# A change to a kernel

A Trainium2 kernel in Tile. Each change is traced through the code before it is run; then its result is given, and at the end why.

## The inputs

From the reference program:

~~~python
kernel_name = 'mk_decoder_preln_d2_seqx_r4_bdb4b0'
~~~

The reference program's inputs, by name, type and shape:

~~~text
x: float32 [32, 128, 256]
ctx_1024: float32 [32, 128, 256]
L0_attn_Wq: float32 [256, 256]
L0_attn_bq: float32 [256]
L0_attn_Wk: float32 [256, 256]
L0_attn_bk: float32 [256]
L0_attn_Wv: float32 [256, 256]
L0_attn_bv: float32 [256]
L0_xattn_W_Q: float32 [16, 256, 16]
L0_xattn_W_K: float32 [16, 256, 16]
L0_xattn_W_V: float32 [16, 256, 16]
L0_xattn_g_w: float32 [256, 256]
L0_xattn_g_b: float32 [256]
L0_xattn_out_w: float32 [256, 256]
L0_xattn_out_b: float32 [256]
L0_ffn_Wg: float32 [256, 8]
L0_ffn_W1: float32 [8, 256, 512]
L0_ffn_W2: float32 [8, 256, 512]
L0_ffn_W3: float32 [8, 512, 256]
L1_attn_omega_proj_w: float32 [2016, 256]
L1_attn_omega_proj_b: float32 [2016]
L1_attn_omega_out_w: float32 [256, 64]
L1_attn_omega_out_b: float32 [256]
L1_attn_vq_proj_in_w: float32 [64, 256]
L1_attn_vq_proj_in_b: float32 [64]
L1_attn_vq_proj_out_w: float32 [256, 64]
L1_attn_vq_proj_out_b: float32 [256]
L1_attn_codebook: float32 [64, 64]
L1_attn_omega_mix: float32 []
L1_attn_vq_mix: float32 []
L1_attn_norm_w: float32 [256]
L1_xattn_Wq: float32 [256, 256]
L1_xattn_bq: float32 [256]
L1_xattn_Wk: float32 [256, 16]
L1_xattn_bk: float32 [16]
L1_xattn_Wv: float32 [256, 16]
L1_xattn_bv: float32 [16]
L1_ffn_routing_W: float32 [8, 256]
L1_ffn_expert_bias: float32 [8]
L1_ffn_sW1: float32 [256, 128]
L1_ffn_sb1: float32 [128]
L1_ffn_sW2: float32 [128, 256]
L1_ffn_sb2: float32 [256]
L1_ffn_rW1: float32 [8, 256, 128]
L1_ffn_rb1: float32 [8, 128]
L1_ffn_rW2: float32 [8, 128, 256]
L1_ffn_rb2: float32 [8, 256]
~~~

## The kernel

This version passes the check below. Parts that the changes do not touch are left out, as marked.

~~~python
from contextlib import ExitStack
import concourse.bass as bass
from concourse import mybir
from concourse._compat import with_exitstack
from concourse.masks import make_identity
F32 = mybir.dt.float32
I32 = mybir.dt.int32
AF = mybir.ActivationFunctionType
ALU = mybir.AluOpType
AX = mybir.AxisListType
P = 128
B = 32
D = 256
NC = D // P
GB = 4
NG = B // GB
GT = GB * P
H = 16
HD = 16
E = 8
FF0 = 512
NF0 = FF0 // P
OM = 64
NBLK = 2 * B + E - 1
NX = 2 * NC * FF0 + NF0 * D
NREG = 12
REGION = (B + 1) * P
W = D + 2
# ... lines 29 to 39 left out
WB = dict(q=(0, 256), k=(256, 256), v=(512, 272), kr=(784, 128), g=(912, 256), o=(1168, 256))
N_WB = 1424
class K:
    def __init__(self, ctx, tc, ins, out):
        self.ctx, self.tc, self.nc, self.ins, self.out = ctx, tc, tc.nc, ins, out
        nc = self.nc
        self.const = const = ctx.enter_context(tc.tile_pool(name="const", bufs=1))
        self.ps = ctx.enter_context(
            tc.tile_pool(name="ps", bufs=4, space=bass.MemoryType.PSUM)
        )
        self.lnp = ctx.enter_context(tc.tile_pool(name="ln", bufs=2))
        self.n = 0
        self.x = [const.tile([P, GB, D], F32, name=f"x{g}", tag=f"x{g}") for g in range(NG)]
        self.load_x(0)
        self.rows = self.load("rows", [1, N_ROWS1])
        self.cols = self.load("cols", [P, N_COLS])
        self.ident = const.tile([P, P], F32, name="ident", tag="ident")
        make_identity(nc, self.ident)
        self.ones = const.tile([1, P], F32, name="ones", tag="ones")
# ... lines 59 to 65 stand in the diff
        ]
        self.vp = [
            const.tile([P, GB, 2 * HD], F32, name=f"vp{g}", tag=f"vp{g}") for g in range(NG)
# ... lines 69 to 72 left out
    def load(self, name, shape):
        t = self.const.tile(shape, F32, name=f"w_{name}", tag=f"w_{name}")
        self.nc.sync.dma_start(out=t, in_=self.ins[name])
        return t
    def load_x(self, g):
        src = self.ins["x"].rearrange("b p d -> p b d")
        self.nc.sync.dma_start(out=self.x[g], in_=src[:, g * GB : (g + 1) * GB, :])
    def load_rest(self):
# ... lines 81 to 87 stand in the diff
        self.wE = self.load("wE", [P, NC, 2 * D])
        self.wr1 = self.load("wr1", [P, NC, E])
        self.rw1 = self.load("rw1", [P, E, NC, P])
# ... lines 91 to 97 stand in the diff
        o, n = ROWS[name]
        if o < N_ROWS1:
            return self.rows[0:1, o : o + n]
# ... lines 101 to 107 left out
    def bank(self, shape, tag="m"):
        self.n += 1
        return self.ps.tile(shape, F32, name=f"ps{self.n}", tag=tag)
# ... lines 111 to 114 left out
    def project(self, out, xT, w, i, bias=None):
        for c in range(NC):
            self.nc.tensor.matmul(
                out, lhsT=xT[:, c, i * P : (i + 1) * P], rhs=w(c),
                start=c == 0, stop=c == NC - 1 and bias is None,
            )
        if bias is not None:
            self.bias_mm(out, bias)
    def stats(self, g):
        nc = self.nc
        x = self.x[g]
        st = self.lnp.tile([P, GB, 6], F32, name="ln_st")
        mv = self.lnp.tile([P, GB, 2], F32, name="ln_mv")
        ve = self.lnp.tile([P, GB], F32, name="ln_ve")
        rs = self.lnp.tile([P, GB], F32, name="ln_rs")
        for i in range(GB):
            nc.vector.bn_stats(st[:, i, :], x[:, i, :])
            nc.vector.bn_aggr(mv[:, i, :], st[:, i, :])
# ... lines 133 to 138 stand in the diff
            inst = self.nc.vector.tensor_scalar(
                h[:, i, 0:D], self.x[g][:, i, :], mv[:, i, 0:1], rs[:, i : i + 1], ALU.subtract, ALU.mult
            ).ins
            self.order(inst, behind)
        return h
    def order(self, inst, behind):
        if behind is not None:
            self.tc.add_manual_dep(
                inst, behind.name,
                mybir.DependencyInfo(mybir.DependencyClass.NoSync, mybir.DependencyReason.DATA),
# ... lines 149 to 179 stand in the diff
        self.k, self.nc, self.name, self.p1, self.p2 = k, nc, name, p1, p2
        self.tri = self.tile([P, P], "tri")
        nc.sync.dma_start(out=self.tri, in_=k.ins["before"])
        consts = self.tile([P, E + NBLK + 2 * B + 1], "consts")
        nc.sync.dma_start(out=consts, in_=k.ins["cconst"])
        o = [0, E, E + NBLK, E + NBLK + B, E + NBLK + B + 1, E + NBLK + 2 * B + 1]
        self.region, self.blocks, self.starts, self.part, self.tok = (
            consts[:, a:b] for a, b in zip(o, o[1:])
        )
        self.ones = self.tile([P, P], "ones")
        nc.vector.memset(self.ones, 1.0)
        self.cum = self.tile([P, B + 1, E], "cum")
# ... lines 192 to 198 stand in the diff
        nc.vector.memset(empty[:, D:], -1.0)
        for e in range(E):
            to = self.xs[e * REGION : (e + 1) * REGION, :].rearrange("(n p) w -> p n w", p=P)
            nc.sync.dma_start(out=to, in_=empty.unsqueeze(1).to_broadcast([P, REGION // P, W]))
        self.ys = pd.tile([(NBLK + 2 * B) * P, D], F32, name=f"{name}_ys", tag=f"{name}_ys")
    def tile(self, shape, name, dtype=F32):
        return self.p1.tile(shape, dtype, name=f"{self.name}_{name}", tag=f"{self.name}_{name}")
    def work(self, shape, name, dtype=F32):
# ... lines 207 to 226 stand in the diff
        self.both = self.work([P, GB, E], "both")
        nc.vector.tensor_add(self.both, self.sel[0], self.sel[1])
        for i in range(GB):
            b = g * GB + i
            nc.vector.tensor_add(self.cum[:, b + 1, :], self.cum[:, b, :], self.both[:, i, :])
        return top
    def scatter(self, table, key, src, rows):
        inst = self.nc.gpsimd.indirect_dma_start(
            out=table, out_offset=bass.IndirectOffsetOnAxis(ap=rows, axis=0), in_=src, in_offset=None,
        ).ins
        key = f"{self.name}_{key}"
        self.k.tc.declare_no_dep(inst, group=key, reason="every row that is read is written once")
        self.k.tc.add_to_no_dep_group(key, inst)
        return inst
    def place(self, g, h):
        nc = self.nc
        pp = self.k.bank([P, GB, E])
        nc.tensor.matmul(pp, lhsT=self.tri, rhs=self.both, start=True, stop=False)
        nc.tensor.matmul(pp, lhsT=self.ones, rhs=self.cum[:, g * GB : (g + 1) * GB, :], start=False, stop=True)
        at = self.work([P, GB, E], "at")
        nc.vector.tensor_add(at, pp, self.region.unsqueeze(1).to_broadcast([P, GB, E]))
        m = self.work([P, GB, E], "m")
        self.rows = []
        for n in range(2):
            nc.vector.tensor_mul(m, self.sel[n], at)
            row = self.work([P, GB], f"row{n}")
            nc.vector.tensor_reduce(row, m, AX.X, ALU.add)
            rowi = self.work([P, GB], f"rowi{n}", I32)
            nc.vector.tensor_copy(rowi, row)
            self.rows.append(rowi)
    def store(self, h, i, behind=None):
# ... lines 258 to 263 stand in the diff
        nc.tensor.matmul(pn, lhsT=self.ones, rhs=self.cum[:, B, :], start=True, stop=True)
        count = self.tile([P, E], "count")
        nc.vector.tensor_copy(count, pn)
        need = self.tile([P, E, B], "need")
        nc.vector.tensor_tensor(
            need, count.unsqueeze(2).to_broadcast([P, E, B]),
            self.starts.unsqueeze(1).to_broadcast([P, E, B]), ALU.is_gt,
        )
        nb = self.tile([P, E], "nb")
# ... lines 273 to 277 left out
        M = E - 1
        over = lambda v: v.unsqueeze(1).to_broadcast([P, NBLK, M])
# ... lines 280 to 302 left out
    def load_regs(self, b0):
        why = "counts of tokens, held to the table's range by min and max on the chip"
        n = min(NREG, NBLK - b0)
        load = self.nc.values_load_multi_w_load_instructions
# ... lines 307 to 310 left out
        _, rs = load(
# ... lines 312 to 320 left out
    def address(self, j, xb):
# ... lines 322 to 325 left out
        to = self.work([P, 1], "toi", I32)
# ... lines 327 to 330 left out
    def collect(self, g, yg):
        n = GB * 2 * P
        src = self.ys[NBLK * P + g * n : NBLK * P + (g + 1) * n, :].rearrange("(i p n) d -> p i n d", p=P, n=2)
        self.nc.sync.dma_start(out=yg, in_=src)
# ... lines 335 to 341 stand in the diff
    def __init__(self, k, g, pool):
        self.k, self.g, self.pool = k, g, pool
        self.disp = k.disp
        self.stats = k.stats(g)
    def tile(self, shape, name, **kw):
        return self.pool.tile(shape, F32, name=f"{self.name}_{name}", **kw)
    def norm(self, behind=None):
        self.h = self.tile([P, GB, W], "h", bufs=2)
        self.k.normed(self.g, self.h, self.stats, behind)
# ... lines 351 to 366 stand in the diff
        gs = slice(g * GB, (g + 1) * GB)
# ... lines 368 to 421 stand in the diff
        for c in range(NC):
# ... lines 423 to 445 stand in the diff
        tc.tile_pool(name="a1", bufs=1) as p1,
        tc.tile_pool(name="a2", bufs=2) as p2,
    ):
        wA = p1.tile([P, NC, 3 * D], F32, name="a_w")
        nc.scalar.dma_start(out=wA, in_=k.ins["wA"])
        k.load_rest()
        later()
        for g in range(NG):
            h = k.layernorm(g)
            hT = k.transposed(p2.tile([P, NC, GT], F32, name="a_hT"), h)
            soft = {}
            for what, w0 in (("k", D), ("v", 2 * D)):
                e = p2.tile([P, NC, GB, P], F32, name=f"a_e{what}")
                rs = p2.tile([P, NC, GB], F32, name=f"a_rs{what}")
# ... lines 460 to 477 left out
            ek, rk = soft["k"]
            ev, rv = soft["v"]
            nc.vector.tensor_scalar_mul(rk, rk, 1.0 / 16.0)
            eq = p2.tile([P, GB, D], F32, name="a_eq")
# ... lines 482 to 497 left out
            for c in range(NC):
                pt = k.bank([P, GB, P])
# ... lines 500 to 508 left out
            for i2 in range(GB // 2):
                pt = k.bank([P, 2, D])
# ... lines 511 to 544 left out
def stage_b(k, p1):
    nc, tc = k.nc, k.tc
    PR = H // 2
    with (
        tc.tile_pool(name="b2", bufs=2) as p2,
        tc.tile_pool(name="b3", bufs=3) as p3,
        tc.tile_pool(name="c2", bufs=1) as pc,
    ):
        trig, decay, ob = k.trig, k.decay, k.ob
# ... lines 554 to 577 left out
            def norm(self, behind=None):
                self.h = k.normed(self.g, k.lnp.tile([P, GB, D], F32, name="h"), self.stats, behind)
            def turn(self):
                k.transposed(self.cT, self.c)
                k.transposed(self.hT, self.h)
# ... lines 583 to 601 left out
            def project(self):
                i = self.i
                pqk = k.bank([P, 2 * D])
                k.project(pqk[:, 0:D], self.group.hT, lambda c: k.wb("q", c), i)
                k.project(pqk[:, D : 2 * D], self.group.cT, lambda c: k.wb("k", c), i)
                pv = k.bank([P, D + HD])
                for c in range(NC):
                    nc.tensor.matmul(
                        pv, lhsT=self.group.cT[:, c, i * P : (i + 1) * P], rhs=k.wb("v", c),
                        start=c == 0, stop=False,
                    )
                k.bias_mm(pv[:, D : D + HD], "E_bv")
                ra = p2.tile([P, 2 * D], F32, name="b_ra")
                rb = p2.tile([P, 2 * D], F32, name="b_rb")
                nc.vector.tensor_mul(ra, pqk, cos)
                pairs = pqk.rearrange("p (m two) -> p m two", two=2)
                rb2 = rb.rearrange("p (m two) -> p m two", two=2)
                for u in range(2):
                    nc.vector.tensor_mul(rb2[:, :, u], pairs[:, :, 1 - u], sin2[:, :, u])
                self.qk = p2.tile([P, 2 * D], F32, name="b_qk")
                nc.gpsimd.tensor_tensor(self.qk, ra, rb, ALU.add)
                pairs = pv[:, 0:D].rearrange("p (m s d) -> p m s d", s=2, d=HD)
                for s in range(2):
                    nc.scalar.copy(self.v[:, s, :, s, :], pairs[:, :, s, :])
                nc.scalar.copy(k.vp[self.g][:, i, 0:HD], pv[:, D : D + HD])
            def turn(self):
                pt = k.bank([P, 2, NC, P])
                for s in range(2):
                    for c in range(NC):
                        o = s * D + c * P
                        nc.tensor.transpose(pt[:, s, c, :], self.qk[:, o : o + P], k.ident)
                self.qT = p2.tile([P, NC, P], F32, name="b_qT")
                nc.scalar.copy(self.qT, pt[:, 0])
                self.kT = p2.tile([P, NC, 2, P], F32, name="b_kT")
                for s in range(2):
                    nc.scalar.activation(
                        self.kT[:, :, s, :], pt[:, 1], AF.Copy, scale=k.col("parity", s)
                    )
# ... lines 640 to 667 left out
            def norm(self):
                pt = k.bank([P, D])
                for c in range(NC):
                    nc.tensor.transpose(pt[:, c * P : (c + 1) * P], self.rT[:, c, :], k.ident)
                self.ret = p3.tile([P, H, HD], F32, name="b_ret")
                nc.scalar.copy(self.ret, pt.rearrange("p (h d) -> p h d", d=HD))
                sq = p2.tile([P, H, HD], F32, name="b_sq")
                nc.scalar.activation(sq, self.ret, AF.Square)
                var = p2.tile([P, H], F32, name="b_var")
                nc.vector.tensor_reduce(var, sq, AX.X, ALU.add)
                nc.vector.tensor_scalar(var, var, 1.0 / HD, GN_EPS, ALU.mult, ALU.add)
                rs = p2.tile([P, H], F32, name="b_rs")
                k.rsqrt(rs, var, H)
                self.last = nc.gpsimd.tensor_tensor(
                    self.ret, self.ret, rs.unsqueeze(2).to_broadcast([P, H, HD]), ALU.mult
                ).ins
                xs = k.x[self.g][:, self.i, :]
                k.order(nc.gpsimd.tensor_tensor(xs, xs, ob, ALU.add).ins, self.last)
# ... lines 686 to 752 left out
def stage_c(k):
    nc, tc = k.nc, k.tc
    with (
        tc.tile_pool(name="c1", bufs=1) as p1,
        tc.tile_pool(name="c3", bufs=3) as p3,
    ):
# ... lines 759 to 765 left out
        class Block:
# ... lines 767 to 770 left out
            def turn(self):
                pt = k.bank([P, NC, P])
                for c in range(NC):
                    nc.tensor.transpose(pt[:, c, :], self.xb[:, c * P : (c + 1) * P], k.ident)
                self.xT = p3.tile([P, NC, P], F32, name="c_xT")
                nc.scalar.copy(self.xT, pt)
# ... lines 777 to 788 left out
            def turn_hidden(self):
# ... lines 790 to 792 left out
                self.hid = p3.tile([P, NF0, P], F32, name="c_hid", bufs=2)
                nc.vector.tensor_copy(self.hid, ph)
            def down(self):
                py = k.bank([P, D])
                for f in range(NF0):
                    nc.tensor.matmul(
                        py, lhsT=self.hid[:, f, :], rhs=weights(self.j, 2 * NC * FF0 + f * D, D),
# ... lines 800 to 804 left out
        with tc.manual_schedule(engines={mybir.EngineType.PE, mybir.EngineType.SP}):
# ... lines 806 to 810 left out
            for j in range(NBLK):
                this, nxt, far = (live.get(j + n) for n in range(3))
# ... lines 813 to 823 left out
    with tc.tile_pool(name="cy", bufs=2) as p2:
        for g in range(NG):
            d.collect(g, p2.tile([P, GB, 2, D], F32, name="c_yg"))
def stage_d(k, later):
    nc, tc = k.nc, k.tc
    NE = OM * OM
    with (
        tc.tile_pool(name="d1", bufs=1) as p1,
        ExitStack() as late,
    ):
# ... lines 834 to 845 left out
        with tc.tile_pool(name="dw", bufs=1) as pw:
# ... lines 847 to 883 left out
        p2 = late.enter_context(tc.tile_pool(name="d2", bufs=2))
        G = p1.tile([OM, B, OM], F32, name="d_G")
        NB = 8
        for b8 in range(B // NB):
# ... lines 888 to 899 left out
            nc.vector.tensor_add(
                G[:, bs, :], om[:, bs, :],
                k.ident[0:OM, 0:OM].unsqueeze(1).to_broadcast([OM, NB, OM]),
            )
            nc.vector.scalar_tensor_tensor(G[:, bs, :], m2, -0.5, G[:, bs, :], ALU.mult, ALU.add)
            nc.vector.scalar_tensor_tensor(G[:, bs, :], pc, 1.0 / 6.0, G[:, bs, :], ALU.mult, ALU.add)
        def normalized(v, n, name):
# ... lines 907 to 913 stand in the diff
            nc.vector.tensor_scalar_mul(vn, v, ss)
            return vn
        def flipped(v, n, name):
            pt = k.bank([OM, n])
            nc.tensor.transpose(pt, v, k.ident[0:n, 0:n])
            t = p1.tile([OM, n], F32, name=f"d_t{name}")
            nc.vector.tensor_copy(t, pt)
# ... lines 921 to 936 left out
        nc.vector.tensor_add(sc, sc, w["iota"])
# ... lines 938 to 949 left out
        add = p1.tile([OM, D], F32, name="d_add")
# ... lines 951 to 956 left out
        for g in range(NG):
            y = ys[g]
            pt = k.bank([OM, GB, P])
# ... lines 960 to 973 left out
            ss = p2.tile([P, GB], F32, name="d_ss")
            rs = p2.tile([P, GB], F32, name="d_rs")
            for i2 in range(GB // 2):
                pl = k.bank([P, 2, D], "s")
# ... lines 978 to 994 left out
def stage_e(k):
    nc, tc = k.nc, k.tc
    J = R = 4
    with (
        tc.tile_pool(name="e1", bufs=1) as p1,
        tc.tile_pool(name="e2", bufs=2) as p2,
        tc.tile_pool(name="f1", bufs=2) as pf,
    ):
        pads = []
        for i in range(2):
# ... lines 1005 to 1010 stand in the diff
                self.stats = k.stats(g)
# ... lines 1012 to 1020 stand in the diff
                    nc.tensor.matmul(
                        pq, lhsT=k.wE[:, c, j * P : (j + 1) * P], rhs=self.hT[:, c, :],
                        start=c == 0, stop=c == NC - 1,
                    )
                nc.scalar.activation(self.qT[:, j], pq, AF.Identity, bias=k.col("E_bq", j))
        class Seq:
# ... lines 1027 to 1029 left out
            def largest(self):
                ps = [k.bank([P, J, P], "s") for _ in range(R)]
                for j in range(J):
                    for r in range(R):
                        rows = slice(32 * r, 32 * r + HD)
# ... lines 1035 to 1042 left out
            def less(self):
                pm = k.bank([P, J, P])
                flat = self.pad.rearrange("p m d -> p (m d)")
                for j in range(J):
                    nc.tensor.transpose(pm[:, j, :], flat[:, j * P : (j + 1) * P], k.ident)
                self.qm = p2.tile([P, J, P], F32, name="e_qm")
                self.less_by = nc.vector.tensor_add(self.qm, pm, self.group.qT[:, :, self.i, :]).ins
            def scores(self):
                self.e = p2.tile([P, R, J, P], F32, name="e_e")
                for r in range(R):
# ... lines 1053 to 1059 stand in the diff
                    rows = slice(32 * c, 32 * c + 32)
                    nc.tensor.matmul(
                        po[rows], lhsT=k.vp[self.g][:, self.i, :], rhs=self.e[:, :, :, rows],
                        start=True, stop=True,
# ... lines 1064 to 1066 left out
            def back(self):
                pt = k.bank([P, 4, 4, 32])
# ... lines 1069 to 1074 left out
                nc.vector.reciprocal(rc, pt[:, :, :, HD])
                t = p2.tile([P, D], F32, name="e_t")
                self.last = nc.vector.tensor_mul(
                    t.rearrange("p (c q d) -> p q c d", c=4, q=4), pt[:, :, :, 0:HD],
                    rc.unsqueeze(3).to_broadcast([P, 4, 4, HD]),
                ).ins
                xs = k.x[self.g][:, self.i, :]
# ... lines 1082 to 1092 stand in the diff
                    seqs[b] = Seq(groups[b // GB], b % GB)
# ... lines 1094 to 1110 stand in the diff
                    this.scores()
                if before:
# ... lines 1113 to 1146 stand in the diff
        tc.tile_pool(name="f2", bufs=1) as p1,
        tc.tile_pool(name="f3", bufs=3) as p3,
    ):
        hot = p1.tile([E, NBLK], F32, name="f_hot")
        nc.vector.tensor_scalar(hot, d.be[0:E, :], d.part[0:E, :], None, ALU.is_equal)
        pb = k.bank([P, NBLK])
        nc.tensor.matmul(pb, lhsT=k.rb1, rhs=hot, start=True, stop=True)
        bias = p1.tile([P, NBLK], F32, name="f_bias")
        nc.vector.tensor_copy(bias, pb)
        class Block:
# ... lines 1157 to 1161 left out
            def turn(self):
                pt = k.bank([P, NC, P])
                for c in range(NC):
                    nc.tensor.transpose(pt[:, c, :], self.xb[:, c * P : (c + 1) * P], k.ident)
                self.xT = p3.tile([P, NC, P], F32, name="f_xT")
                nc.scalar.copy(self.xT, pt)
                self.to = d.address(self.j, self.xb)
            def up(self):
# ... lines 1170 to 1177 left out
            def turn_hidden(self):
                ph = k.bank([P, P], "s")
                nc.tensor.transpose(ph, self.u, k.ident)
                self.hid = p3.tile([P, P], F32, name="f_hb")
                nc.scalar.activation(self.hid, ph, AF.Silu, bias=bias[:, self.j : self.j + 1])
            def down(self):
                py = k.bank([P, D])
                nc.tensor.matmul(
                    py, lhsT=self.hid, rhs=k.rw2[:, self.at, :].rearrange("p n f -> p (n f)"),
                    start=True, stop=True,
                )
# ... lines 1189 to 1201 stand in the diff
    with tc.tile_pool(name="fy", bufs=4) as p2:
        for g in range(NG):
            d.collect(g, p2.tile([P, GB, 2, D], F32, name="f_yg"))
            store(k, g)
def store(k, g):
    to = k.out.rearrange("b p d -> p b d")
    k.nc.sync.dma_start(out=to[:, g * GB : (g + 1) * GB, :], in_=k.x[g])
def stages_abc(k):
    tc = k.tc
    with (
        tc.tile_pool(name="r1", bufs=1) as p1,
        tc.tile_pool(name="r2", bufs=2) as p2,
        tc.tile_pool(name="rd", bufs=1, space=bass.MemoryType.DRAM) as pd,
    ):
        with tc.tile_pool(name="b1", bufs=1) as pb:
# ... lines 1217 to 1222 left out
def stages_def(k):
    tc = k.tc
    k.load_late()
    with (
        tc.tile_pool(name="g1", bufs=1) as p1,
        tc.tile_pool(name="g2", bufs=2) as p2,
        tc.tile_pool(name="gd", bufs=1, space=bass.MemoryType.DRAM) as pd,
# ... lines 1230 to 1241 left out
def constants():
    import numpy as np
    L = P
    base = (np.arange(0, HD, 2) + 0.4 * HD) / (1.4 * HD)
    power = (np.arange(-(L // 2), L - L // 2) / 512.0)[:, None]
    scale = base[None, :] ** power
    half = HD // 2
    ang = np.arange(L)[:, None] * (1.0 / 10000.0 ** (np.arange(half) / half))[None, :]
    sin, cos = np.sin(ang), np.cos(ang)
    sign = np.array([-1.0, 1.0])
    trig = np.empty((L, 2, 2, H, half, 2))
    for n, s in enumerate((scale, 1.0 / scale)):
        trig[:, 0, n] = (cos * s)[:, None, :, None]
        trig[:, 1, n] = (sin * s)[:, None, :, None] * sign
    gammas = 1.0 - np.exp(np.linspace(np.log(1.0 / 32.0), np.log(1.0 / 512.0), H))
# ... lines 1257 to 1263 stand in the diff
    cconst = np.concatenate([np.arange(E) * REGION, np.arange(NBLK), np.arange(B) * P])
# ... lines 1265 to 1271 stand in the diff
    a = {n: np.asarray(v) for n, v in inputs.items()}
    def chunks(w):
        return w.reshape(NC, P, -1).transpose(1, 0, 2)
    heads = lambda w: w.transpose(1, 0, 2).reshape(D, H * HD)
    rep_w = np.zeros((D, 4, 2 * HD), np.float32)
    rep_w[:, :, :HD] = a["L1_xattn_Wk"][:, None, :]
    rep_b = np.zeros((4, 2 * HD), np.float32)
# ... lines 1279 to 1285 left out
    wu = np.zeros((D, OM, OM), np.float32)
    wu[:, up_r, up_c] = a["L1_attn_omega_proj_w"].T
    bu = np.zeros((OM, OM), np.float32)
    bu[up_r, up_c] = a["L1_attn_omega_proj_b"]
    rows = np.concatenate([
        a["L0_attn_bq"], a["L1_xattn_bv"], a["L1_attn_vq_proj_in_b"], a["L1_attn_vq_proj_out_b"],
    ])[None, :]
    cols = np.concatenate([
        a["L0_attn_bk"].reshape(NC, P).T, a["L0_attn_bv"].reshape(NC, P).T, rep_b.reshape(P, 1),
# ... lines 1295 to 1300 stand in the diff
        wA=chunks(np.concatenate([a["L0_attn_Wq"].T, a["L0_attn_Wk"].T, a["L0_attn_Wv"].T], axis=1)),
        wB=chunks(np.concatenate([
            heads(a["L0_xattn_W_Q"]), heads(a["L0_xattn_W_K"]), heads(a["L0_xattn_W_V"]), a["L1_xattn_Wv"],
            rep_w.reshape(D, P), a["L0_xattn_g_w"].T, a["L0_xattn_out_w"].T,
        ], axis=1)),
        outb=np.broadcast_to(a["L0_xattn_out_b"], (P, D)),
        wg0=chunks(a["L0_ffn_Wg"]),
        wx=np.concatenate([
            w12.reshape(E, 2, NC, P, FF0).transpose(0, 3, 2, 1, 4).reshape(E, P, -1),
# ... lines 1310 to 1315 left out
        ob=np.broadcast_to(a["L1_attn_omega_out_b"], (OM, D)),
        normw=np.broadcast_to(a["L1_attn_norm_w"], (P, D)),
        mix=np.broadcast_to(np.stack([a["L1_attn_omega_mix"], a["L1_attn_vq_mix"]]).reshape(1, 2), (P, 2)),
        wE=chunks(spread(a["L1_xattn_Wq"])),
        wr1=chunks(a["L1_ffn_routing_W"].T),
# ... lines 1321 to 1327 stand in the diff
    return {n: np.ascontiguousarray(v) for n, v in out.items()}
def kernel(**inputs):
    import concourse.bacc as _bacc
# ... lines 1331 to 1344 left out
~~~

## The check

Each version is built for the chip and then run in the instruction-level simulator with its race detector on. The run must end, and the outputs must be finite and agree with the reference within bounds. A version can fail by a data race, a semaphore race, a deadlock, NaN or inf, wrong values, a read of memory that it has not written, or a refusal by the build. The simulator fills memory that was never written with NaN and refuses most reads of bytes that still belong to an earlier tile. Tile gives a tile its slot at its first write; tiles of one tag take their slots in the order in which the code first writes them, while other ready work may be reordered; a deadlock over slots is found when the kernel is built.

## Change 1, to the kernel above

~~~diff
--- before.py
+++ after.py
@@ -59,7 +59,7 @@
         nc.vector.memset(self.ones, 1.0)
         self.mhalf = const.tile([P, GB * H], F32, name="mhalf", tag="mhalf")
         nc.vector.memset(self.mhalf, -0.5)
-        self.half = const.tile([P, GB * E], F32, name="half", tag="half")
+        self.half = const.tile([P, 2, GB], F32, name="half", tag="half")
         nc.vector.memset(self.half, 0.5)
         self.kp = [
             const.tile([P, GT], F32, name=f"kp{g}", tag=f"kp{g}") for g in range(NG)
@@ -81,7 +81,6 @@
         for g in range(1, NG):
             self.load_x(g)
         self.wg0 = self.load("wg0", [P, NC, E])
-        self.tri = self.load("tri", [P, E, E])
     def load_late(self):
         self.const = self.ctx.enter_context(self.tc.tile_pool(name="late", bufs=1))
         self.rows2 = self.load("rows2", [1, N_ROWS - N_ROWS1])
@@ -91,7 +90,7 @@
         self.rw2 = self.load("rw2", [P, E, D])
         self.sw1 = self.load("sw1", [P, NC, P])
         self.sw2 = self.load("sw2", [P, D])
-        self.rb2 = self.load("rb2", [E + 1, D])
+        self.rb2 = self.load("rb2", [P, D])
         self.rb1 = self.load("rb1", [E, P])
         self.eb = self.load("eb", [P, E])
     def row(self, name):
@@ -133,6 +132,20 @@
         nc.vector.tensor_scalar_add(ve, mv[:, :, 1], LN_EPS)
         self.rsqrt(rs, ve, GB)
         return mv, rs
+    def shift(self, stats):
+        mv, rs = stats
+        nb = self.lnp.tile([P, GB], F32, name="ln_nb")
+        self.nc.vector.scalar_tensor_tensor(nb, mv[:, :, 0], -1.0, rs, ALU.mult, ALU.mult)
+        return nb
+    def normed_act(self, g, h, stats, behind=None):
+        nb = self.shift(stats)
+        for i in range(GB):
+            inst = self.nc.scalar.activation(
+                h[:, i, 0:D], self.x[g][:, i, :], AF.Identity, bias=nb[:, i : i + 1],
+                scale=stats[1][:, i : i + 1],
+            ).ins
+            self.order(inst, behind)
+        return h
     def normed(self, g, h, stats, behind=None):
         mv, rs = stats
         for i in range(GB):
@@ -149,31 +162,18 @@
             )
     def layernorm(self, g, pool=None, name="h"):
         return self.normed(g, (pool or self.lnp).tile([P, GB, D], F32, name=name), self.stats(g))
-    def transposed(self, out, h):
+    def transposed(self, out, h, act=False):
         nc = self.nc
         for c in range(NC):
             pt = self.bank([P, GB, P])
             for i in range(GB):
                 nc.tensor.transpose(pt[:, i, :], h[:, i, c * P : (c + 1) * P], self.ident)
             to = out[:, c, :].rearrange("p (i t) -> p i t", i=GB)
-            if c == 0:
+            if c == 0 or act:
                 nc.scalar.copy(to, pt)
             else:
                 nc.vector.tensor_copy(to, pt)
         return out
-    def ranks(self, pool, v, behind=None):
-        nc = self.nc
-        by_e = v.unsqueeze(3).to_broadcast([P, GB, E, E])
-        by_j = v.unsqueeze(2).to_broadcast([P, GB, E, E])
-        gt = pool.tile([P, GB, E, E], F32, name="rk_gt", bufs=1)
-        eq = pool.tile([P, GB, E, E], F32, name="rk_eq", bufs=1)
-        rank = pool.tile([P, GB, E], F32, name="rk")
-        self.order(nc.vector.tensor_tensor(gt, by_j, by_e, ALU.is_gt).ins, behind)
-        self.order(nc.vector.tensor_tensor(eq, by_j, by_e, ALU.is_equal).ins, behind)
-        nc.vector.tensor_mul(eq, eq, self.tri.unsqueeze(1).to_broadcast([P, GB, E, E]))
-        nc.vector.tensor_add(gt, gt, eq)
-        nc.vector.tensor_reduce(rank, gt, AX.X, ALU.add)
-        return rank
 class Dispatch:
     def __init__(self, k, name, p1, p2, pd):
         nc = k.nc
@@ -192,7 +192,9 @@
         nc.vector.memset(self.cum[:, 0, :], 0.0)
         self.spare = self.tile([P, NBLK], "spare")
         nc.vector.tensor_scalar(self.spare, self.blocks, float(P), self.part, ALU.mult, ALU.add)
-        self.wt = [self.tile([P, B], f"wt{n}") for n in range(2)]
+        self.wt = self.tile([P, 2, B], "wt")
+        self.down = self.tile([P, E], "down")
+        nc.vector.tensor_scalar(self.down, self.blocks[:, 0:E], -1.0, float(E), ALU.mult, ALU.add)
         self.xs = pd.tile([E * REGION, W], F32, name=f"{name}_xs", tag=f"{name}_xs")
         empty = self.tile([P, W], "empty")
         nc.vector.memset(empty[:, 0:D], 0.0)
@@ -207,20 +209,27 @@
         return self.p2.tile(
             shape, dtype, name=f"{self.name}_{name}", tag=f"{self.name}_{name}", bufs=8 if name in ("to", "toi") else 2
         )
-    def choose(self, g, rank, v, h):
+    def choose(self, g, v, h, behind=None):
         nc = self.nc
-        self.sel, top = [], []
+        down = self.down.unsqueeze(1).to_broadcast([P, GB, E])
+        over = lambda t: t.unsqueeze(2).to_broadcast([P, GB, E])
+        self.sel = []
+        top = self.work([P, 2, GB], "top")
         m = self.work([P, GB, E], "m")
         for n in range(2):
+            self.k.order(nc.vector.tensor_reduce(top[:, n], v, AX.X, ALU.max).ins, behind)
+            nc.vector.tensor_tensor(m, v, over(top[:, n]), ALU.is_equal)
+            nc.vector.tensor_mul(m, m, down)
+            first = self.work([P, GB], f"first{n}")
+            nc.vector.tensor_reduce(first, m, AX.X, ALU.max)
             s = self.work([P, GB, E], f"sel{n}")
-            nc.vector.tensor_single_scalar(s, rank, float(n), ALU.is_equal)
-            nc.vector.tensor_mul(m, s, v)
-            t = self.work([P, GB], f"top{n}")
-            nc.vector.tensor_reduce(t, m, AX.X, ALU.add)
+            nc.vector.tensor_tensor(s, down, over(first), ALU.is_equal)
             self.sel.append(s)
-            top.append(t)
-        nc.vector.tensor_mul(m, self.sel[0], self.blocks[:, 0:E].unsqueeze(1).to_broadcast([P, GB, E]))
-        nc.vector.tensor_reduce(h[:, :, D], m, AX.X, ALU.add)
+            if n == 0:
+                nc.vector.tensor_scalar(h[:, :, D], first, -1.0, float(E), ALU.mult, ALU.add)
+                left = self.work([P, GB, E], "left")
+                nc.vector.scalar_tensor_tensor(left, s, -3e38, v, ALU.mult, ALU.add)
+                v = left
         nc.vector.scalar_tensor_tensor(
             h[:, :, D + 1], h[:, :, D], 0.0, self.tok[:, g * GB : (g + 1) * GB], ALU.mult, ALU.add
         )
@@ -258,6 +267,7 @@
         for rowi in self.rows:
             inst = self.scatter(self.xs, "xs", h[:, i, :], rowi[:, i : i + 1])
             self.k.order(inst, behind)
+        return inst
     def finish(self):
         nc = self.nc
         pn = self.k.bank([P, E])
@@ -335,7 +345,7 @@
         for i in range(GB):
             x = self.k.x[g][:, i, :]
             for n in range(2):
-                w = self.wt[n][:, g * GB + i : g * GB + i + 1]
+                w = self.wt[:, n, g * GB + i : g * GB + i + 1]
                 self.nc.vector.scalar_tensor_tensor(x, yg[:, i, n, :], w, x, ALU.mult, ALU.add)
 class Route:
     name = "c"
@@ -351,16 +361,16 @@
     def turn(self):
         self.hT = self.tile([P, NC, GT], "hT")
         self.k.transposed(self.hT, self.h)
-    def logits(self, w):
+    def logits(self, w, first=0, n=GB):
         k = self.k
-        pl = k.bank([P, GB, E])
-        for i in range(GB):
-            k.project(pl[:, i, :], self.hT, lambda c: w[:, c, :], i)
+        pl = k.bank([P, n, E])
+        for i in range(n):
+            k.project(pl[:, i, :], self.hT, lambda c: w[:, c, :], first + i)
         return pl
     def place(self):
         self.disp.place(self.g, self.h)
     def store(self, i, behind=None):
-        self.disp.store(self.h, i, behind)
+        return self.disp.store(self.h, i, behind)
 class RouteC(Route):
     def choose(self):
         k, nc, g, d = self.k, self.k.nc, self.g, self.disp
@@ -368,54 +378,63 @@
         pl = self.logits(k.wg0)
         lg = self.pool.tile([P, GB, E], F32, name="c_lg")
         nc.vector.tensor_copy(lg, pl)
-        top = d.choose(g, k.ranks(self.pool, lg), lg, self.h)
+        top = d.choose(g, lg, self.h)
         ex = self.pool.tile([P, GB], F32, name="c_ex")
-        nc.vector.tensor_sub(ex, top[1], top[0])
+        nc.vector.tensor_sub(ex, top[:, 1], top[:, 0])
         nc.scalar.activation(ex, ex, AF.Exp)
         p = self.pool.tile([P, GB], F32, name="c_p")
         nc.vector.tensor_scalar_add(p, ex, 1.0)
-        nc.vector.reciprocal(d.wt[0][:, gs], p)
-        nc.vector.tensor_mul(d.wt[1][:, gs], ex, d.wt[0][:, gs])
+        nc.vector.reciprocal(d.wt[:, 0, gs], p)
+        nc.vector.tensor_mul(d.wt[:, 1, gs], ex, d.wt[:, 0, gs])
 class RouteF(Route):
     name = "f"
+    def norm(self, behind=None):
+        self.h = self.tile([P, GB, W], "h", bufs=3)
+        self.k.normed_act(self.g, self.h, self.stats, behind)
     def turn(self):
-        self.hT = self.tile([P, NC, GT], f"hT{self.g}", bufs=1)
-        self.k.transposed(self.hT, self.h)
-    def choose(self):
-        k, nc, g, d = self.k, self.k.nc, self.g, self.disp
-        gs = slice(g * GB, (g + 1) * GB)
-        pl = self.logits(k.wr1)
-        lg = self.tile([P, GB, E], "lg")
-        nc.vector.tensor_add(lg, pl, k.eb.unsqueeze(1).to_broadcast([P, GB, E]))
-        ex = self.tile([P, GB, E], "ex")
-        nc.vector.scalar_tensor_tensor(ex, lg, -1.0, lg, ALU.mult, ALU.min)
+        self.hT = self.tile([P, NC, GT], f"hT{self.g % (NG - 1)}", bufs=1)
+        self.k.transposed(self.hT, self.h, act=True)
+        self.lg = self.tile([P, GB, E], "lg")
+    def choose(self, half):
+        k = self.k
+        n = GB // 2
+        pl = self.logits(k.wr1, half * n, n)
+        k.nc.vector.tensor_add(
+            self.lg[:, half * n : (half + 1) * n], pl, k.eb.unsqueeze(1).to_broadcast([P, n, E])
+        )
+    def rank(self, behind=None):
+        d = self.disp
+        self.top = d.choose(self.g, self.lg, self.h, behind)
+        self.sel = d.sel
+    def share(self, behind=None):
+        nc, k, g, lg = self.k.nc, self.k, self.g, self.top
+        ex = self.tile([P, 2, GB], "ex")
+        k.order(nc.vector.scalar_tensor_tensor(ex, lg, -1.0, lg, ALU.mult, ALU.min).ins, behind)
         nc.scalar.activation(ex, ex, AF.Exp)
-        z = self.tile([P, GB, E], "z")
+        z = self.tile([P, 2, GB], "z")
         nc.vector.tensor_scalar_add(z, ex, 2.0)
         nc.vector.reciprocal(z, z)
         nc.vector.tensor_mul(z, z, ex)
-        z2 = self.tile([P, GB, E], "z2")
+        z2 = self.tile([P, 2, GB], "z2")
         nc.vector.tensor_mul(z2, z, z)
-        s = self.tile([P, GB, E], "s")
+        s = self.tile([P, 2, GB], "s")
         nc.vector.tensor_scalar_mul(s, z2, 1.0 / 17.0)
         for n in range(7, 0, -1):
             nc.vector.scalar_tensor_tensor(s, s, 1.0 / (2 * n + 1), z2, ALU.add, ALU.mult)
         nc.vector.scalar_tensor_tensor(s, s, 1.0, z, ALU.add, ALU.mult)
-        nc.vector.tensor_scalar_max(lg, lg, 0.0)
-        nc.vector.scalar_tensor_tensor(s, s, 2.0, lg, ALU.mult, ALU.add)
-        self.act = self.tile([P, GB, E], "act")
-        nc.gpsimd.tensor_tensor(
-            self.act.rearrange("p i e -> p (i e)"), s.rearrange("p i e -> p (i e)"), k.half, ALU.pow
-        )
-    def rank(self, behind=None):
-        k, nc, g, d = self.k, self.k.nc, self.g, self.disp
-        rank = k.ranks(self.pool, self.act, behind)
-        top = d.choose(g, rank, self.act, self.h)
-        for n in range(2):
-            nc.vector.tensor_copy(d.wt[n][:, g * GB : (g + 1) * GB], top[n])
-        self.cf = self.tile([P, GB, E + 1], f"cf{g}", bufs=1)
-        nc.vector.memset(self.cf[:, :, E:], 1.0)
-        nc.vector.scalar_tensor_tensor(self.cf[:, :, 0:E], rank, 2.0, self.act, ALU.is_lt, ALU.mult)
+        nc.vector.tensor_scalar_max(z, lg, 0.0)
+        nc.vector.scalar_tensor_tensor(s, s, 2.0, z, ALU.mult, ALU.add)
+        self.s = s
+    def root(self, behind=None):
+        nc, k, g, d = self.k.nc, self.k, self.g, self.disp
+        wt = d.wt[:, :, g * GB : (g + 1) * GB]
+        k.order(nc.gpsimd.tensor_tensor(wt, self.s, k.half, ALU.pow).ins, behind)
+        self.cf = cf = k.cf[:, g]
+        m = self.tile([P, GB, E], "m")
+        over = lambda n: wt[:, n].unsqueeze(2).to_broadcast([P, GB, E])
+        nc.gpsimd.tensor_tensor(cf[:, :, 0:E], self.sel[0], over(0), ALU.mult)
+        nc.gpsimd.tensor_tensor(m, self.sel[1], over(1), ALU.mult)
+        nc.gpsimd.tensor_tensor(cf[:, :, 0:E], cf[:, :, 0:E], m, ALU.add)
     def hidden(self):
         k, nc = self.k, self.k.nc
         ph = k.bank([P, GT], "s")
@@ -423,23 +442,26 @@
             nc.tensor.matmul(ph, lhsT=k.sw1[:, c, :], rhs=self.hT[:, c, :], start=c == 0, stop=c == NC - 1)
         self.hid = self.tile([P, GT], "hid")
         nc.scalar.activation(self.hid, ph, AF.Silu, bias=k.col("F_sb1"))
-        pt = k.bank([E + 1, GB, P])
-        for i in range(GB):
-            nc.tensor.transpose(pt[:, i, :], self.cf[:, i, :], k.ident)
-        self.cfT = self.tile([E + 1, GB, P], "cfT", bufs=1)
+    def turn_shares(self):
+        k, nc = self.k, self.k.nc
+        pt = k.bank([P, P])
+        nc.tensor.transpose(pt, self.cf.rearrange("p i e -> p (i e)"), k.ident)
+        self.cfT = self.tile([P, P], "cfT")
         nc.scalar.copy(self.cfT, pt)
     def shared(self):
         k, nc = self.k, self.k.nc
-        for i2 in range(GB // 2):
-            py = k.bank([P, 2, D])
-            for u in range(2):
-                i = 2 * i2 + u
-                nc.tensor.matmul(
-                    py[:, u, :], lhsT=self.hid[:, i * P : (i + 1) * P], rhs=k.sw2, start=True, stop=False
-                )
-                nc.tensor.matmul(py[:, u, :], lhsT=self.cfT[:, i, :], rhs=k.rb2, start=False, stop=True)
-            xs = k.x[self.g][:, 2 * i2 : 2 * i2 + 2, :]
-            nc.vector.tensor_add(xs, py, xs)
+        py = [k.bank([P, D], "ms"[i % 2]) for i in range(GB)]
+        for i in range(GB):
+            rows = slice(32 * i, 32 * i + E + 1)
+            nc.tensor.matmul(
+                py[i], lhsT=self.cfT[rows, :], rhs=k.rb2[rows, :], start=True, stop=False,
+            )
+        for i in range(GB):
+            nc.tensor.matmul(
+                py[i], lhsT=self.hid[:, i * P : (i + 1) * P], rhs=k.sw2, start=False, stop=True
+            )
+            xs = k.x[self.g][:, i, :]
+            nc.vector.tensor_add(xs, py[i], xs)
 def stage_a(k, later):
     nc, tc = k.nc, k.tc
     with (
@@ -907,7 +929,7 @@
             sq = p1.tile([n, OM], F32, name=f"d_sq{name}")
             ss = p1.tile([n, 1], F32, name=f"d_ss{name}")
             nc.scalar.activation(sq, v, AF.Square, accum_out=ss)
-            nc.gpsimd.tensor_tensor(ss, ss, k.half[0:n, 0:1], ALU.pow)
+            nc.gpsimd.tensor_tensor(ss, ss, k.half[0:n, 0, 0:1], ALU.pow)
             nc.vector.tensor_scalar_max(ss, ss, NORM_EPS)
             nc.vector.reciprocal(ss, ss)
             vn = p1.tile([n, OM], F32, name=f"d_vn{name}")
@@ -1005,6 +1027,9 @@
             t = p1.tile([P, H, 2 * HD], F32, name=f"e_pad{i}")
             nc.gpsimd.memset(t, 0.0)
             pads.append(t)
+        k.cf = p1.tile([P, NG, GB, 32], F32, name="f_cf")
+        nc.gpsimd.memset(k.cf, 0.0)
+        nc.gpsimd.memset(k.cf[:, :, :, E : E + 1], 1.0)
         class Group:
             def __init__(self, g):
                 self.g = g
@@ -1012,9 +1037,9 @@
                 self.hT = p2.tile([P, NC, GT], F32, name="e_hT")
                 self.qT = p2.tile([P, J, GB, P], F32, name="e_qT")
             def norm(self, behind=None):
-                self.h = k.normed(self.g, k.lnp.tile([P, GB, D], F32, name="h"), self.stats, behind)
+                self.h = k.normed_act(self.g, k.lnp.tile([P, GB, D], F32, name="h"), self.stats, behind)
             def turn(self):
-                k.transposed(self.hT, self.h)
+                k.transposed(self.hT, self.h, act=True)
             def queries(self, j):
                 pq = k.bank([P, GB, P])
                 for c in range(NC):
@@ -1053,7 +1078,7 @@
                     rows = slice(32 * r, 32 * r + HD + 1)
                     ps = k.bank([P, J, P], "s")
                     nc.tensor.matmul(ps, lhsT=self.keys[rows, :], rhs=self.qm[rows], start=True, stop=True)
-                    nc.scalar.activation(self.e[:, r], ps, AF.Exp, scale=1.0 / 16.0)
+                    self.exp_by = nc.scalar.activation(self.e[:, r], ps, AF.Exp, scale=1.0 / 16.0).ins
             def values(self):
                 po = k.bank([P, R, J, 32])
                 for c in range(4):
@@ -1082,11 +1107,12 @@
                 self.summed = nc.gpsimd.tensor_tensor(xs, xs, t, ALU.add).ins
         with tc.manual_schedule(engines={mybir.EngineType.PE}):
             groups = {0: Group(0), 1: Group(1)}
-            groups[0].norm()
-            groups[1].norm()
+            for g in range(2):
+                groups[g].norm()
             groups[0].turn()
             for j in range(J):
                 groups[0].queries(j)
+            groups[1].turn()
             seqs, routes = {}, {}
             def seq(b):
                 if 0 <= b < B and b not in seqs:
@@ -1094,17 +1120,26 @@
                 return seqs.get(b)
             seq(0).largest()
             seq(0).less()
-            for b in range(B + 12):
+            for b in range(B + 1):
                 g, i = divmod(b, GB)
                 before, this, nxt = seq(b - 1), seq(b), seq(b + 1)
+                def route(n):
+                    lag, rest = divmod(b - n, GB)
+                    return routes[lag] if rest == 0 and lag in routes else None
                 if nxt:
                     nxt.largest()
                 if g + 1 < NG:
-                    if i == 0:
-                        groups[g + 1].turn()
-                    else:
-                        for j in ((0, 1), (2, 3), ())[i - 1]:
-                            groups[g + 1].queries(j)
+                    for j in ((0, 1), (2,), (3,), ())[i]:
+                        groups[g + 1].queries(j)
+                if i == 3 and g + 2 < NG:
+                    groups[g + 2].turn()
+                for n, half in ((9, 0), (10, 1)):
+                    if r := route(n):
+                        r.choose(half)
+                if r := route(7):
+                    r.turn()
+                if r := route(12):
+                    r.place()
                 if before:
                     before.values()
                 if this:
@@ -1113,34 +1148,67 @@
                     before.back()
                 if nxt:
                     nxt.less()
-                last = before.last if before else None
-                if i == 1 and g + 2 < NG:
+                if b >= 5 and i == 1:
+                    routes[g - 1] = RouteF(k, g - 1, pf)
+                if i == 0 and g + 2 < NG:
                     groups[g + 2] = Group(g + 2)
                 if i == 2 and g + 2 < NG:
-                    groups[g + 2].norm(last)
-                for n, what in enumerate(("start", "norm", "turn", "choose", "rank", "place")):
-                    lag, rest = divmod(b - 5 - n, GB)
-                    if rest == 0 and 0 <= lag < NG:
-                        if what == "start":
-                            routes[lag] = RouteF(k, lag, pf)
-                        elif what == "norm":
-                            routes[lag].norm(last)
-                        elif what == "rank":
-                            routes[lag].rank(nxt.less_by if nxt else None)
-                            if lag == NG - 1:
-                                k.disp.finish()
-                        else:
-                            getattr(routes[lag], what)()
-                lag, rest = divmod(b - 10, GB)
-                if 0 <= lag < NG - 1:
-                    routes[lag].store(rest, before.summed if before else None)
-                lag = b - B - 1
-                if 0 <= lag < NG:
-                    routes[lag].hidden()
-                if 0 <= lag - 1 < NG:
-                    routes[lag - 1].shared()
+                    groups[g + 2].norm(this.exp_by)
+                if r := route(6):
+                    r.norm(this.exp_by if this else None)
+                less_by = nxt.less_by if nxt else None
+                if r := route(11):
+                    r.rank(less_by)
+                if r := route(12):
+                    r.share(less_by)
+                lag, rest = divmod(b - 13, GB)
+                if lag in routes:
+                    last = routes[lag].store(rest, before.summed)
+                    if rest == 0:
+                        routes[lag].root(last)
+            r6, r7 = routes[NG - 2], RouteF(k, NG - 1, pf)
+            routes[NG - 1] = r7
+            r = [routes[g] for g in range(NG)]
             for rest in range(GB):
-                routes[NG - 1].store(rest)
+                last = r[NG - 3].store(rest)
+            r[NG - 3].root(last)
+            r[0].hidden()
+            r[0].turn_shares()
+            r6.choose(0)
+            r6.choose(1)
+            r6.rank()
+            r7.norm()
+            r[0].shared()
+            r6.place()
+            r[1].hidden()
+            r[1].turn_shares()
+            r7.turn()
+            r[1].shared()
+            for rest in range(GB):
+                last = r6.store(rest)
+            r[2].hidden()
+            r7.choose(0)
+            r7.choose(1)
+            r7.rank()
+            r[2].turn_shares()
+            r[2].shared()
+            r[3].hidden()
+            r[3].turn_shares()
+            r7.place()
+            for rest in range(GB):
+                last = r7.store(rest)
+            k.disp.finish()
+            r[3].shared()
+            r6.share()
+            r7.share()
+            r6.root(last)
+            r7.root(last)
+            for g in range(4, NG):
+                r[g].hidden()
+                if g > 4:
+                    r[g - 1].shared()
+                r[g].turn_shares()
+            r[NG - 1].shared()
 def stage_f(k):
     nc, tc, d = k.nc, k.tc, k.disp
     with (
@@ -1189,13 +1257,13 @@
                 yb = p3.tile([P, D], F32, name="f_yb", bufs=8)
                 nc.vector.tensor_copy(yb, py)
                 d.send(self.j, self.to, yb)
-        AHEAD = 8
+        AHEAD = 9
         with tc.manual_schedule(engines={mybir.EngineType.PE, mybir.EngineType.SP}):
             live = {j: Block(j) for j in range(AHEAD)}
-            for j in range(-3, NBLK):
+            for j in range(-4, NBLK):
                 if 0 <= j and j + AHEAD < NBLK:
                     live[j + AHEAD] = Block(j + AHEAD)
-                for n, what in ((3, "turn"), (2, "up"), (1, "turn_hidden"), (0, "down")):
+                for n, what in ((4, "turn"), (3, "up"), (1, "turn_hidden"), (0, "down")):
                     if 0 <= j + n < NBLK:
                         getattr(live[j + n], what)()
                 live.pop(j, None)
@@ -1257,7 +1325,6 @@
     dist = np.arange(L)[None, :] - np.arange(L)[:, None]
     decay = np.where(dist >= 0, gammas[:, None, None] ** np.maximum(dist, 0), 0.0)
     decay = decay.reshape(NC, 4, 2, L, L).transpose(3, 1, 0, 2, 4).reshape(L, 4, 4, L)
-    tri = np.broadcast_to(np.tri(E, k=-1), (P, E, E))
     iota = np.broadcast_to(np.arange(OM), (B, OM))
     before = np.triu(np.ones((P, P)), k=1)
     part = np.arange(P)[:, None]
@@ -1265,7 +1332,7 @@
     cconst = np.concatenate([
         np.broadcast_to(cconst, (P, cconst.size)), part, NBLK * P + 2 * (np.arange(B) * P + part),
     ], axis=1)
-    out = dict(before=before, cconst=cconst, trig=trig.reshape(L, 2, 2 * D), decay=decay, tri=tri, iota=iota)
+    out = dict(before=before, cconst=cconst, trig=trig.reshape(L, 2, 2 * D), decay=decay, iota=iota)
     return {n: np.ascontiguousarray(a, np.float32) for n, a in out.items()}
 def layout(inputs):
     import numpy as np
@@ -1295,6 +1362,9 @@
         a["L1_ffn_sb1"].reshape(P, 1), spread(a["L1_xattn_bq"]).reshape(4, P).T,
         a["L0_xattn_g_b"].reshape(NC, P).T, (np.arange(P)[:, None] // HD % 2 == np.arange(2)).astype(np.float32),
     ], axis=1)
+    rb2 = np.zeros((GB, 32, D), np.float32)
+    rb2[:, 0:E] = a["L1_ffn_rb2"]
+    rb2[:, E] = a["L1_ffn_sb2"]
     w12 = np.stack([a["L0_ffn_W1"], a["L0_ffn_W2"]], axis=1)
     out = dict(
         x=a["x"], ctx=a["ctx_1024"], rows=rows[:, :N_ROWS1], rows2=rows[:, N_ROWS1:], cols=cols,
@@ -1321,7 +1391,7 @@
         rw1=a["L1_ffn_rW1"].reshape(E, NC, P, P).transpose(2, 0, 1, 3),
         rw2=a["L1_ffn_rW2"].transpose(1, 0, 2),
         sw1=chunks(a["L1_ffn_sW1"]), sw2=a["L1_ffn_sW2"],
-        rb2=np.concatenate([a["L1_ffn_rb2"], a["L1_ffn_sb2"][None, :]]), rb1=a["L1_ffn_rb1"],
+        rb2=rb2.reshape(P, D), rb1=a["L1_ffn_rb1"],
         eb=np.broadcast_to(a["L1_ffn_expert_bias"], (P, E)),
     )
     out.update(constants())
~~~

### Trace

1. The diff, in order.
 - `half` becomes [P, 2, GB]. `tri` is no longer loaded. `rb2` grows to [P, D].
 - `shift` and `normed_act` are new (tag `ln_nb`, Identity on ScalarE). `transposed` gains `act`. `ranks` is removed.
 - In Dispatch, `wt` becomes one [P, 2, B] tile, `down` is added, `choose` finds the top two by max, and `store` returns its instruction.
 - `logits` can do half a group. RouteF gets `h` with bufs=3, `hT{g % 7}`, and separate `rank`, `share`, `root`, `turn_shares`. `shared` uses four banks.
 - stage_d indexes the new `half`. stage_e gets `k.cf`, `exp_by`, new lags and a written-out tail.
 - stage_f: AHEAD 9, "turn" at 4, "up" at 3. The host side builds `rb2` as (GB, 32, D).

2. `half`, in `tensor_tensor(wt, self.s, k.half, ALU.pow)`: all three operands are [P, 2, 4] in SBUF on GpSimd, so no PSUM is touched. stage_d's `k.half[0:n, 0, 0:1]` is [n, 1], like `ss`. The shapes agree.

3. Is every byte of `cf` written before the transpose? `memset(k.cf, 0.0)` covers 8*4*32 columns, `memset(k.cf[:, :, :, E : E + 1], 1.0)` sets column 8, and `root` writes 0:8. One group flattens to 4*32 = 128 columns, so `cfT` row 32*i+e is share e of sequence i. `rb2.reshape(P, D)` has the same layout. Closed by the full memset.

4. `shared` runs K=9 matmuls on partitions 32*i to 32*i+8, which are different row tiles. The Trainium skill's PSUM page says different row tiles may not write one bank at the same time. Here `py = [k.bank([P, D], "ms"[i % 2]) ...]` gives four separate tiles, two per tag with four slots each. The `hid` matmul with start=False then adds in the same bank. No shared bank.

5. SBUF growth: `cf` adds 4096 B and the third `h` 4*258*4 = 4128 B. One `hT` goes (4096 B), as do eight small `cf{g}` tiles (144 B each), `rk_gt` and `rk_eq` (1024 B each in this pool), and `cfT` falls from 2048 to 2*512 B. The net is below zero, so space is not the issue.

6. stage_e lags. RouteF(lag) is made at b = 4*lag+5, `norm` at +6, `turn` +7, `choose` +9 and +10, `rank` +11, `place` and `share` +12, `store` +13 to +16, `root` +13. The loop ends at b = 32. Route 6 is normed at 30 and turned at 31; its choose falls in the tail. Route 5 is placed at 32 and stored in the tail. Names exist before use: `exp_by` is set in `scores()`, ahead of both norms in a trip.

7. Slots. Two stats allocations occur per four trips (Group at i=0, RouteF at i=1), and both are read at i=2; bufs=2 holds them. `hT0` is reused by `r7.turn()`, after `r[0].hidden()`, its last reader. `h` of route 3 is written at b = 18, after store(0, 3) at b = 16. `sel` is read by root at 4*lag+13, before the next rank at 4*lag+15; in the tail routes 6 and 7 hold the two slots. No slot cycle appears.

8. Which rows does `store` use? `RouteF.store` is `return self.disp.store(self.h, i, behind)`, and Dispatch's loop is `for rowi in self.rows`. That list lives on the Dispatch, and `place` restarts it with `self.rows = []`. Only `h` belongs to the route. Hence all four stores of a group must be traced before the next group's `place`.

9. Old timing: place at 4*lag+10, then stores at +10 to +13, with the next place at +14. That holds.
 New timing, first trips: b = 12 places route 0; b = 13, 14, 15 store its i = 0, 1, 2 with its own rows. At b = 16, `route(12)` gives divmod(4, 4) = (1, 0), so route 1 is placed first and `d.rows` becomes group 1's. Later in the same trip `divmod(b - 13, GB)` = divmod(3, 4) = (0, 3), so `routes[0].store(3, ...)` scatters group 0's `h[:, 3, :]` with group 1's `rowi[:, 3:4]`.

10. Middle trip b = 20: route 2 is placed, then store(1, 3) uses group 2's rows. The same occurs at 24, 28 and 32. So rows(0, 3) keep the `empty` filling, and rows(k+1, 3) receive sequence (k, 3) for k = 0 to 3. At b = 32 store(4, 3) goes to rows(5, 3). In the tail `r[NG - 3].store(rest)` for rest 3 writes rows(5, 3) again with its own tokens. Groups 5, 6 and 7 use their own rows.

11. Can a Tile dependency repair this? No: the row tile is picked in Python when the code is traced. The scatters also stand in one no-dep group whose stated reason, "every row that is read is written once", no longer holds. The two writes to rows(5, 3) are therefore not ordered by Tile either. Whether the detector resolves rows behind an indirect offset is not visible.

12. Consequence. Sequence (4, 3) or (5, 3) loses its 128 tokens from `xs`. The other shifted tokens sit in regions chosen for another token's experts. `send` fills `ys` at places derived from the token carried in the row (the body of `address` is left out). Nothing printed clears `ys`, a DRAM tile of the f stage. A lost token's pair of rows is thus never written, while `d.collect(g, ...)` loads every pair and `scalar_tensor_tensor(x, yg[:, i, n, :], w, x, ...)` adds them to x. Memory that was never written is NaN, so NaN is the likely way to fail.

13. stage_f: `c_`-stage code is unchanged there; the f blocks hold `xT` over one trip from turn to up (bufs 3), and `u` is turned two trips after `up`. The tile line for `u` is left out, so nothing is concluded from it.

14. Weighing: the stale `self.rows` is certain on every schedule. The lost tokens point to NaN by way of unwritten `ys` rows; an unordered double write to rows(5, 3) or a direct refusal of the read are the neighbouring ways of failing, and plain wrong values would follow if old finite bytes lay there. The forecast is a failure, most likely NaN.

Verdict before the run: it produces NaN or inf (chance of passing: 4 in 100).

### Result

The version failed with a data race.

~~~text
RaceCondition: Single-core race (core 0)
WRITE(g_xs_9059) without proper synchronization with prior op WRITE(g_xs_9059) that updates DMASW0_49 to 368, but this WRITE only waited on DMASW0_49 >= 352. Both are SDMA packets (numbered per (queue, engine) ring, over the whole run, in the order their producers registered them): prior is packet #176 on SWDGE queue 0 (qPoolDynamic) engine 0; current is packet #181 on SWDGE queue 0 (qPoolDynamic) engine 0: same ring (engine 0), but no packet from #176 up to (not including) #181 carries DMB or WB, and a bit on the later packet itself orders nothing before it. Remedy: DMB or WB on the earlier p [cut]
Prior Instruction I-13299 :  PL DMACopy wait:S[DMASW0_49]>=352 out=[dt.float32@g_xs_9059_set:[[258, 33792], [1, 258]]] in=[dt.float32@f_h_12360_set+774:[[1032, 128], [1, 258]], dt.int32@g_rowi0_13252_set+3:[[4, 128], [1, 1]], R[Pool_last_index_13297]] queue=qPoolDynamic mode=Copy oob_is_err=True cce_op=AluOpType.bypass single_packet=False ant_dge_precooked=False  update:S[DMASW0_49]+=16
Current Instruction I-13337 :  PL DMACopy wait:S[DMASW5_49]>=352 out=[dt.float32@g_xs_9059_set:[[258, 33792], [1, 258]]] in=[dt.float32@f_h_12771_set+774:[[1032, 128], [1, 258]], dt.int32@g_rowi0_13252_set+3:[[4, 128], [1, 1]], R[Pool_last_index_13335]] queue=qPoolDynamic mode=Copy oob_is_err=True cce_op=AluOpType.bypass single_packet=False ant_dge_precooked=False  update:S[DMASW5_49]+=16
~~~

## Trying a fix

Step 10 found this: I-13299 sends `f_h_12360` at +774 for (4, 3), and I-13337 sends `f_h_12771` at +774 for (5, 3), both through `g_rowi0_13252`. Neither write to `g_xs_9059` waits for the other. Each route must keep its own row tiles.

~~~diff
--- before.py
+++ after.py
@@ -264,6 +264,6 @@
             nc.vector.tensor_copy(rowi, row)
             self.rows.append(rowi)
-    def store(self, h, i, behind=None):
-        for rowi in self.rows:
+    def store(self, h, rows, i, behind=None):
+        for rowi in rows:
             inst = self.scatter(self.xs, "xs", h[:, i, :], rowi[:, i : i + 1])
             self.k.order(inst, behind)
@@ -370,6 +370,7 @@
     def place(self):
         self.disp.place(self.g, self.h)
+        self.rows = self.disp.rows
     def store(self, i, behind=None):
-        return self.disp.store(self.h, i, behind)
+        return self.disp.store(self.h, self.rows, i, behind)
 class RouteC(Route):
     def choose(self):
~~~

Every scatter then takes the rows of its own `h`, so each row of `xs` has one writer again. The row tiles have two slots: group k+2 is placed at trip 4k+20, after store (k, 3) at 4k+16, and the tail keeps that distance. No memory is added. The remaining risk is a fault in the f stage, which was hidden behind this one, or a left-out direct caller of `Dispatch.store`. A pass is likely. Chance of passing: 80 in 100.

The patched version passed the check.

The run confirms that with each route's own rows the race is gone, and that the rest of the check, stage_f included, passes; it was not run on a chip. The patch cures the fault, adds no order and gives up no part of the change. "each row of `xs` has one writer again" holds for scatters alone: the `empty` fill writes `xs` too. `sel` and `both` stay on the Dispatch, safe while `place` precedes the next `rank`.

## Why change 1 failed

The list `rows` on the shared Dispatch belongs to the group placed last, and `declare_no_dep` makes the author answer for one scatter per row. Before the change, a group's last store preceded the next `place`. A chip would go wrong too: the code sends tokens to other tokens' rows on any schedule, and the Trainium skill's DMA page says that a later DMA on the same engine may finish its write before an earlier one.

The trace in hindsight. Steps 8 to 11 found the cause and the pair, rows(5, 3). The error is in the weighing in step 14, after step 11 left it open "whether the detector resolves rows behind an indirect offset".

NaN was ranked first although it comes later: both scatters stand in stage_e, while `d.collect` with `f_yg` stands at the end of stage_f, after its blocks. Step 12 also rested on the left-out part of `address`; the NaN was never reached by a run. It also lets exactly one of the two sequences lose all its tokens; with the writes unordered, each can lose a part of its rows.

The printed code could have pointed to the answer. Every scatter names the whole `table` as its output and joins the no-dep group, and the starting kernel passes with many such scatters that Tile does not order. A detector judging by the whole-table pattern alone would likely object there too. One that follows the real rows objects where the promise of the group breaks by a row written twice and nothing else orders the two writes. The patched version, which passes with the same no-dep group, agrees with that reading.

To carry over. When a change lets a scatter be traced after its shared index list has been replaced, as by the next `place` here, check whose list it reads. If rows can then be written twice inside a `declare_no_dep` group and nothing else orders the two writes, expect a race at the scatter before any bad value downstream.
